# Attention block, ternary gated FFN, causal attention, int8 linear layer

A Trainium2 kernel in raw Bass, and a series of changes to it. Each change is traced through the code, then its result is given.

The kernel runs two halves of 512 rows through layer norms, a three-head attention, a ternary gated FFN, a sixteen-head causal attention and an int8 linear layer. Each engine has its own instruction stream, and named semaphores are the only order between the streams. The causal attention loops over eight pairs of heads with four windows each; the tensor engine projects, scores, transposes and attends, the scalar engine takes the high halves and exponentials, the vector engine the maxima, reciprocals and low halves, and Pool normalises PR. In this loop the eight PSUM banks are reused by role: 0 and 1 for projections, 2 and 3 for scores, 4 and 5 for transposed probabilities, 6 for attended values and 7 for output projections. The int8 layer quantises each half, transposes it through PSUM into XQT, multiplies, rescales on the vector engine and stores one tile per output DMA.

## The inputs

The reference program's inputs, by name, type and shape:

~~~text
L0_attn_x: float32 [2, 512, 256]
L0_attn_Wq: float32 [3, 256, 256]
L0_attn_Wk: float32 [3, 256, 256]
L0_attn_Wv: float32 [3, 256, 256]
L0_attn_fc_w: float32 [256, 256]
L0_attn_fc_b: float32 [256]
L0_ffn_W_up: float32 [1024, 256]
L0_ffn_W_gate: float32 [1024, 256]
L0_ffn_W_down: float32 [256, 1024]
L1_attn_W_Q: float32 [16, 256, 128]
L1_attn_W_K: float32 [16, 256, 128]
L1_attn_W_V: float32 [16, 256, 128]
L1_attn_W_O: float32 [16, 128, 256]
L1_attn_b_Q: float32 [16, 128]
L1_attn_b_K: float32 [16, 128]
L1_attn_b_V: float32 [16, 128]
L1_attn_b_O: float32 [256]
L1_ffn_weight: float32 [256, 256]
L1_ffn_bias: float32 [256]
~~~

## The kernel

This version passes the check below. Parts that the changes do not touch are left out, as marked.

~~~python
from contextlib import ExitStack
import concourse.bass as bass
from concourse import mybir
F32 = mybir.dt.float32
F32R = mybir.dt.float32r
BF16 = mybir.dt.bfloat16
ALU = mybir.AluOpType
ACT = mybir.ActivationFunctionType
AX = mybir.AxisListType
RADD = bass.bass_isa.ReduceOp.add
P = 128
D = 256
KD = D // P
HALVES = 2
SEQ = 512
CT = SEQ // P
TILES = HALVES * CT
EPS = 1e-5
H0 = 3
DE = 1024
ECH = DE // P
FFN_STEPS = HALVES * ECH
H1 = 16
DH = 128
PAIRS = H1 // 2
WINDOWS = 2 * H1
QSCALE = float(1.0 / (DH ** 0.5))
MASKED = -1e30
W_COLS = KD * 2 * DH
PACK = 4 * W_COLS + 6
QMAX = 127.0
QMIN = -128.0
ROUND = 1.5 * 2.0 ** 23
def build(nc, x, wq0, wk0, wv0, fcT, fcb, wupT, wgateT, wdownT, pack1, bo1, qw, qb, out):
    ctx = ExitStack()
    with ctx:
        def sb(name, shape, dt=F32, where=ctx):
            return where.enter_context(nc.sbuf_tensor(name, shape, dt))
        def sem(name):
            return ctx.enter_context(nc.semaphore(name))
        X = sb("X", [P, TILES, D])
        XN = sb("XN", [P, CT, D])
        XT_hi = sb("XT_hi", [P, KD, HALVES * SEQ], F32R)
        XT_lo = sb("XT_lo", [P, KD, HALVES * SEQ], F32R)
        ident = sb("ident", [P, P])
        ident_b = sb("ident_b", [P, P], BF16)
        ones = sb("ones", [P, P])
        causal = sb("causal", [P, P], BF16)
        neg_half = sb("neg_half", [P, CT])
        fcb_bc = sb("fcb_bc", [P, D])
        bo_bc = sb("bo_bc", [P, D])
        qb_bc = sb("qb_bc", [P, D])
        ws_bc = sb("ws_bc", [P, D])
        wqT = sb("wqT", [P, KD, D], BF16)
        ln_st = sb("ln_st", [P, CT, 6])
        ln_mv = sb("ln_mv", [P, CT, 2])
        ln_ve = sb("ln_ve", [P, CT])
        ln_rs = sb("ln_rs", [P, CT])
        T_up = sb("T_up", [P, KD, DE], F32R)
        T_gate = sb("T_gate", [P, KD, DE], F32R)
# ... lines 61 to 100 left out
        SIL = sb("SIL", [P, 3, SEQ])
        HID = sb("HID", [P, 3, SEQ])
# ... lines 103 to 110 left out
        PR = sb("PR", [P, CT, SEQ])
# ... lines 112 to 121 left out
        XQ1 = sb("XQ1", [P, CT, D])
        XQ2 = sb("XQ2", [P, CT, D])
        XQ_b = sb("XQ_b", [P, CT, D], BF16)
        XQT = sb("XQT", [P, CT, KD, P], BF16)
        Yq = sb("Yq", [P, CT, D])
        OUT = sb("OUT", [P, TILES, D])
        bank = [ctx.enter_context(nc.psum_tensor(f"bank{i}", [P, 512], F32)) for i in range(8)]
        ld_x = [sem(f"ld_x{b}") for b in range(HALVES)]
        ld_qk0, ld_v0, ld_bias, ld_qw = sem("ld_qk0"), sem("ld_v0"), sem("ld_bias"), sem("ld_qw")
        ld_w = [sem(f"ld_w{i}") for i in range(3)]
        ld_pack = sem("ld_pack")
        st_out = sem("st_out")
        pool_step, consts = sem("pool_step"), sem("consts")
        ln_stats, ln_aggr, ln_var = sem("ln_stats"), sem("ln_aggr"), sem("ln_var")
        ln_rstd, ln_norm = sem("ln_rstd"), sem("ln_norm")
        xt_psum, xt_hi, xt_lo = sem("xt_psum"), sem("xt_hi"), sem("xt_lo")
        x_biased, x_added = sem("x_biased"), sem("x_added")
        qw_step, qw_diag = sem("qw_step"), sem("qw_diag")
        pj0_psum, pj0_hi, pj0_done = sem("pj0_psum"), sem("pj0_hi"), sem("pj0_done")
        s0_psum, s0_max, s0_exp = sem("s0_psum"), sem("s0_max"), sem("s0_exp")
        e0_hi, e0_lo, r0 = sem("e0_hi"), sem("e0_lo"), sem("r0")
        o0_psum = sem("o0_psum")
        t_abs, t_sum, t_step, t_neg, t_ready = (sem(n) for n in ("t_abs", "t_sum", "t_step", "t_neg", "t_ready"))
        up_psum, gate_psum, silu_done, prod_done = (sem(n) for n in ("up_psum", "gate_psum", "silu_done", "prod_done"))
        hid_hi, hid_lo, down_done = sem("hid_hi"), sem("hid_lo"), sem("down_done")
        wa_hi, wa_dve, wa_pool = sem("wa_hi"), sem("wa_dve"), sem("wa_pool")
        wb_dve, wb_pool = sem("wb_dve"), sem("wb_pool")
        pj_psum, pj_hi, pj_lo = sem("pj_psum"), sem("pj_hi"), sem("pj_lo")
        s_psum, s_max, s_exp, s_rec, p_norm = (sem(n) for n in ("s_psum", "s_max", "s_exp", "s_rec", "p_norm"))
        t_psum, pt_hi, t_free = sem("t_psum"), sem("pt_hi"), sem("t_free")
        z_psum, z_hi, z_free = sem("z_psum"), sem("z_hi"), sem("z_free")
        o_psum, o_free = sem("o_psum"), sem("o_free")
        q_step, q_ready, qt_psum, qt_done, y_psum, y_scaled, y_done = (
            sem(n) for n in ("q_step", "q_ready", "qt_psum", "qt_done", "y_psum", "y_scaled", "y_done"))
        block = ctx.enter_context(nc.Block())
        LN_BANKS = {0: (0, 1), 1: (6, 7), 2: (0, 1), 3: (0, 1), 4: (0, 1), 5: (4, 5)}
        GF_USES = 2 * H0
        WS_USE, WQT_USE = GF_USES, GF_USES + 1
        def y_use(s, j):
            return GF_USES + 2 + (j if s == 0 else 2 + 6 * (s - 1) + CT + j)
        def v_use(s, m):
            return GF_USES + 4 + 6 * s + m
        def pj0_bank(use):
            return bank[3 + use % 3]
        def q_bank(t):
            return bank[3 * (t % 2)][:].bitcast(BF16)
        def split_mm(pe, dst, a_hi, a_lo, b_hi, b_lo, first, last, share=False):
            pe.matmul(dst, a_hi, b_hi, start=first, stop=False, skip_group_check=share)
            pe.matmul(dst, a_hi, b_lo, start=False, stop=False, skip_group_check=share)
            return pe.matmul(dst, a_lo, b_hi, start=False, stop=last, skip_group_check=share)
        def half_cols(b, c=0, n=CT):
            return slice(b * SEQ + c * P, b * SEQ + (c + n) * P)
        @block.sync
        def _(sp):
            sp.dma_start(X[:, 0:CT, :], x[0].rearrange("(c p) d -> p c d", p=P)).then_inc(ld_x[0], 16)
            sp.dma_start(X[:, CT:TILES, :], x[1].rearrange("(c p) d -> p c d", p=P)).then_inc(ld_x[1], 16)
            sp.dma_start(Wv_sb[:], wv0.rearrange("h (k p) e -> p (h k) e", p=P)).then_inc(ld_v0, 16)
            sp.dma_start(fcT_sb[:], fcT.rearrange("(k p) o -> p k o", p=P)).then_inc(ld_v0, 16)
            for i, w in enumerate((wupT, wgateT)):
                sp.dma_start(wraw[:, i, :].rearrange("p (k e) -> p k e", k=KD),
                             w.rearrange("(k p) e -> p k e", p=P)).then_inc(ld_w[i], 16)
            sp.dma_start(wraw[:, 2, :].rearrange("p (k d) -> p k d", k=ECH),
                         wdownT.rearrange("(k p) d -> p k d", p=P)).then_inc(ld_w[2], 16)
            sp.dma_start(stage[:], pack1[0]).then_inc(ld_pack, 16)
            with sp.Fori(1, PAIRS) as p:
                sp.wait_ge(wb_dve, p)
                sp.wait_ge(wb_pool, p)
                sp.dma_start(stage[:], pack1[p]).then_inc(ld_pack, 16)
            for b in range(HALVES):
                for c in range(CT):
                    t = CT * b + c
                    sp.wait_ge(y_done, t + 1)
                    sp.dma_start(out[b, c * P:(c + 1) * P, :], OUT[:, t, :]).then_inc(st_out, 16)
            sp.wait_ge(st_out, 16 * TILES)
        @block.tensor
        def _(pe):
            def layernorm_turn(k):
                b = k % 2
                b0, b1 = LN_BANKS[k]
                for c in range(CT):
                    pe.wait_ge(ln_norm, CT * k + c + 1)
                    for j, bk in enumerate((b0, b1)):
                        mm = pe.transpose(bank[bk][:, c * P:(c + 1) * P], XN[:, c, j * P:(j + 1) * P], ident[:])
                mm.then_inc(xt_psum, 1)
            pe.wait_ge(consts, 1)
            for g in range(GF_USES):
                h = g % H0
                pe.wait_ge(*((ld_qk0, 32) if g < H0 else (ld_v0, 32)))
                if g >= 3:
                    pe.wait_ge(pj0_done, g - 2)
# ... lines 212 to 246 left out
            def scores0(s, m):
                b, h = divmod(s, H0)
                i = CT * s + m
                if i >= 3:
                    pe.wait_ge(s0_exp, i - 2)
                for k in range(KD):
                    mm = split_mm(pe, bank[i % 3][:], XT_hi[:, k, half_cols(b, m, 1)], XT_lo[:, k, half_cols(b, m, 1)],
                                  Y_hi[:, k, :], Y_lo[:, k, :], k == 0, k == KD - 1)
                mm.then_inc(s0_psum, 1)
# ... lines 256 to 329 left out
            for q in range(FFN_STEPS - 2, FFN_STEPS):
                down(q)
                if q == FFN_STEPS - 2:
                    layernorm_turn(4)
            def project_qk(w, ww, which):
                b, h = divmod(ww % 4, 2)
                use3 = 3 * ww + which
                pe.wait_ge(pj_lo, 3 * w + which - 1)
                for k in range(KD):
                    cols = slice(h * DH, (h + 1) * DH)
                    mm = split_mm(pe, bank[use3 % 2][:], W_hi[:, which, k, cols], W_lo[:, which, k, cols],
                                  XT_hi[:, k, half_cols(b)], XT_lo[:, k, half_cols(b)], k == 0, k == KD - 1)
                mm.then_inc(pj_psum, 1)
            def project_v(w, ww):
                b, part = divmod(ww % 4, 2)
                use3 = 3 * ww + 2
                pe.wait_ge(pj_lo, 3 * w + 1)
                for i in range(2):
                    c = 2 * part + i
                    for k in range(KD):
                        mm = split_mm(pe, bank[use3 % 2][:, i * 2 * DH:(i + 1) * 2 * DH],
                                      XT_hi[:, k, half_cols(b, c, 1)], XT_lo[:, k, half_cols(b, c, 1)],
                                      W_hi[:, 2, k, :], W_lo[:, 2, k, :], k == 0, k == KD - 1)
                mm.then_inc(pj_psum, 1)
            def scores(w, ww, c):
                slot = ww % 2
                if c == 0:
                    pe.wait_ge(pj_lo, 3 * w + 2)
                if not (isinstance(w, int) and w == 0 and c < 2):
                    pe.wait_ge(s_exp, 4 * w + c - 1)
                n = max((c + 1) * P, 2 * P)
                dst = bank[2 + c % 2]
                cols = slice(c * P, (c + 1) * P)
                pe.matmul(dst[:, 0:n], Q_hi[:, slot, cols], K_hi[:, slot, 0:n], start=True, stop=False)
                pe.matmul(dst[:, cols], ident_b[:], causal[:], start=False, stop=False, skip_group_check=True)
                pe.matmul(dst[:, 0:n], Q_hi[:, slot, cols], K_lo[:, slot, 0:n], start=False, stop=False)
                pe.matmul(dst[:, 0:n], Q_lo[:, slot, cols], K_hi[:, slot, 0:n], start=False,
                          stop=True).then_inc(s_psum, 1)
            def turn(w, c):
                pe.wait_ge(p_norm, 4 * w + c + 1)
                pe.wait_ge(t_free, 4 * w + c + 1)
                for j in range(c + 1):
                    mm = pe.transpose(bank[4 + c % 2][:, j * P:(j + 1) * P], PR[:, c, j * P:(j + 1) * P], ident[:])
                mm.then_inc(t_psum, 1)
            def attend(w, ww, p):
                b, h = divmod(ww, 2)
                pe.wait_ge(t_free, 4 * w + 6)
                pe.wait_ge(z_free, w + 1)
                if h == 0:
                    pe.wait_ge(pj_lo, 12 * p + 6 * (b + 1))
                for j in range(CT):
                    q0 = min(j * P, SEQ - 2 * P)
                    v = (slice(None), CT * b + j, slice(h * DH, (h + 1) * DH))
                    mm = split_mm(pe, bank[6][:, q0:SEQ], V_hi[v], V_lo[v], PT_hi[:, j, q0:SEQ], PT_lo[:, j, q0:SEQ],
                                  j == 0, j == CT - 1, share=True)
                mm.then_inc(z_psum, 1)
            def project_out(p, b):
                pe.wait_ge(wb_dve, p + 1)
                pe.wait_ge(wb_pool, p + 1)
                pe.wait_ge(z_free, 4 * p + 2 * b + 3)
                for r in range(2):
                    pe.wait_ge(o_free, 4 * p + 2 * b + r + 1)
                    for i in range(2):
                        cols = slice((2 * r + i) * P, (2 * r + i + 1) * P)
                        for h in range(2):
                            mm = split_mm(pe, bank[7][:, i * D:(i + 1) * D], Z_hi[:, h, cols], Z_lo[:, h, cols],
                                          WO_hi[:, h, :], WO_lo[:, h, :], h == 0, h == 1)
                    mm.then_inc(o_psum, 1)
            def pair(p, last):
                for ww in range(4):
                    w = 4 * p + ww
                    ahead = not (last and ww >= 2)
                    for c in range(CT):
                        turn(w, c)
                        if not (last and ww == 3):
                            scores(w + 1, ww + 1, c)
                    if ahead:
                        if ww == 2:
                            pe.wait_ge(wa_dve, p + 2)
                            pe.wait_ge(wa_pool, p + 2)
                        project_qk(w + 2, ww + 2, 0)
                    attend(w, ww, p)
                    if ahead:
                        project_qk(w + 2, ww + 2, 1)
                        project_v(w + 2, ww + 2)
                    if ww % 2 == 1:
                        project_out(p, ww // 2)
                    if last and ww == 3:
                        int8_linear(0)
            def int8_linear(b):
                for c in range(CT):
                    t = CT * b + c
                    pe.wait_ge(q_ready, t + 1)
                    if t >= 2:
                        pe.wait_ge(qt_done, t - 1)
                    turned = q_bank(t)
                    for k in range(KD):
                        mm = pe.transpose(turned[:, k * P:(k + 1) * P],
                                          XQ_b[:, c, k * P:(k + 1) * P], ident_b[:])
                    mm.then_inc(qt_psum, 1)
                for c in range(CT):
                    t = CT * b + c
                    pe.wait_ge(qt_done, t + 1)
                    if t >= 2:
                        pe.wait_ge(y_scaled, t - 1)
                    for k in range(KD):
                        mm = pe.matmul(bank[1 + t % 2][:, 0:D], XQT[:, c, k, :], wqT[:, k, :],
                                       start=(k == 0), stop=(k == KD - 1))
                    mm.then_inc(y_psum, 1)
            pe.wait_ge(wa_dve, 1)
            pe.wait_ge(wa_pool, 1)
            pe.wait_ge(xt_lo, 10)
            for w in range(2):
# ... lines 443 to 465 left out
        def _(act):
# ... lines 467 to 469 left out
            for dst, row in ((fcb_bc, fcb), (bo_bc, bo1), (qb_bc, qb)):
                act.dma_start(dst[:], row.rearrange("(a d) -> a d", a=1).to_broadcast([P, D])).then_inc(ld_bias, 16)
            def layernorm_hi(k):
                b = k % 2
                act.wait_ge(xt_psum, k + 1)
                for j, bk in enumerate(LN_BANKS[k]):
                    act.copy(XT_hi[:, j, half_cols(b)], bank[bk][:]).then_inc(xt_hi, 1)
            for g in range(GF_USES):
                act.wait_ge(pj0_psum, g + 1)
                act.mul(GF_hi[:, g, :, :].rearrange("p k e -> p (k e)"), pj0_bank(g)[:],
                        1.0 / D ** 0.5 if g < H0 else 1.0 / H0).then_inc(pj0_hi, 1)
            layernorm_hi(0)
            layernorm_hi(1)
            def y_hi(s):
                for j in range(KD):
                    use = y_use(s, j)
                    act.wait_ge(pj0_psum, use + 1)
                    act.copy(Y_hi[:, j, :], pj0_bank(use)[:]).then_inc(pj0_hi, 1)
            y_hi(0)
            for s in range(HALVES * H0):
                def exp0(m):
                    i = CT * s + m
                    act.wait_ge(s0_max, i + 1)
                    if s > 0:
                        act.wait_ge(e0_lo, CT * (s - 1) + m + 1)
                    act.activation(E0[:, m, :], bank[i % 3][:], ACT.Exp, bias=nmax0[:, m:m + 1], scale=1.0,
                                   accum_out=sum0[:, m:m + 1]).then_inc(s0_exp, 1)
                def v_hi(m):
                    use = v_use(s, m)
                    act.wait_ge(pj0_psum, use + 1)
                    act.wait_ge(r0, CT * s + m + 1)
                    act.activation(V0_hi[:, m, :], pj0_bank(use)[:, 0:D], ACT.Copy,
                                   scale=rec0[:, m:m + 1]).then_inc(pj0_hi, 1)
# ... lines 503 to 510 left out
            def silu(q):
                act.wait_ge(up_psum, q + 1)
                if q >= 3:
                    act.wait_ge(prod_done, q - 2)
                act.activation(SIL[:, q % 3, :], bank[2 + q % 2][:], ACT.Silu, scale=tscale[:, 0:1]).then_inc(silu_done, 1)
            def hidden_hi(q):
                act.wait_ge(prod_done, q + 1)
                if q >= 3:
                    act.wait_ge(down_done, q - 2)
                act.copy(HID_hi[:, q % 3, :], HID[:, q % 3, :]).then_inc(hid_hi, 1)
            layernorm_hi(2)
            act.wait_ge(t_step, 2)
# ... lines 523 to 529 left out
            layernorm_hi(4)
            def project_hi(w, ww, which):
                b, h = divmod(ww % 4, 2)
                use3 = 3 * ww + which
                act.wait_ge(pj_psum, 3 * w + which + 1)
                src = bank[use3 % 2][:]
                if which == 2:
                    t0 = CT * b + 2 * h
                    ins = act.copy(V_hi[:, t0:t0 + 2, :].rearrange("p t e -> p (t e)"), src)
                else:
                    dst = (Q_hi, K_hi)[which][:, ww % 2, :]
                    ins = act.activation(dst, src, ACT.Identity, bias=bqk[:, 2 * which + h:2 * which + h + 1], scale=1.0)
                ins.then_inc(pj_hi, 1)
            def exp1(w, c):
                act.wait_ge(s_max, 4 * w + c + 1)
                act.activation(PR[:, c, 0:(c + 1) * P], bank[2 + c % 2][:, 0:(c + 1) * P], ACT.Exp,
                               bias=nmax1[:, c:c + 1], scale=1.0, accum_out=sum1[:, c:c + 1]).then_inc(s_exp, 1)
            def probs_hi(w, c):
                act.wait_ge(t_psum, 4 * w + c + 1)
                act.copy(PT_hi[:, 0:c + 1, c * P:(c + 1) * P],
                         bank[4 + c % 2][:, 0:(c + 1) * P].rearrange("p (j q) -> p j q", q=P)).then_inc(pt_hi, 1)
            def z_high(w, h):
                act.wait_ge(z_psum, w + 1)
                act.activation(Z_hi[:, h, :], bank[6][:], ACT.Identity, bias=bv[:, h:h + 1], scale=1.0).then_inc(z_hi, 1)
            act.wait_ge(wa_dve, 1)
            for w in range(2):
                for which in range(3):
                    project_hi(w, w, which)
            for c in range(CT):
                exp1(0, c)
            layernorm_hi(5)
            act.wait_ge(wb_dve, 1)
            def pair(p, last):
                for ww in range(4):
                    w = 4 * p + ww
                    ahead = not (last and ww >= 2)
                    for c in range(CT):
                        probs_hi(w, c)
                        if not (last and ww == 3):
                            exp1(w + 1, c)
                    if ahead:
                        if ww == 2:
                            act.wait_ge(wa_dve, p + 2)
                        project_hi(w + 2, ww + 2, 0)
                    if ww == 0:
                        act.wait_ge(wb_dve, p + 1)
                    z_high(w, ww % 2)
                    if ahead:
                        project_hi(w + 2, ww + 2, 1)
                        project_hi(w + 2, ww + 2, 2)
            with act.Fori(0, PAIRS - 1) as p:
                pair(p, False)
            pair(PAIRS - 1, True)
            for t in range(TILES):
                act.wait_ge(qt_psum, t + 1)
                c = t % CT
                if t >= CT:
                    act.wait_ge(y_psum, t - CT + 1)
                act.copy(XQT[:, c, :, :].rearrange("p k n -> p (k n)"),
                         q_bank(t)[:, 0:D]).then_inc(qt_done, 1)
        @block.gpsimd
        def _(pool):
            pool.memset(ident[:], 0.0).then_inc(pool_step, 1)
            pool.memset(causal[:], 0.0).then_inc(pool_step, 1)
            pool.memset(ones[:], 1.0).then_inc(pool_step, 1)
            pool.memset(neg_half[:], -0.5).then_inc(pool_step, 1)
            pool.wait_ge(pool_step, 4)
            pool.affine_select(out=ident[:], in_=ident[:], compare_op=ALU.not_equal, fill=1.0, base=0,
                               pattern=[[-1, P]], channel_multiplier=1).then_inc(pool_step, 1)
            pool.affine_select(out=causal[:], in_=causal[:], compare_op=ALU.is_ge, fill=MASKED, base=0,
                               pattern=[[-1, P]], channel_multiplier=1).then_inc(pool_step, 1)
            pool.wait_ge(pool_step, 6)
            pool.tensor_copy(ident_b[:], ident[:]).then_inc(consts, 1)
            def rstd(k):
                pool.wait_ge(ln_var, k + 1)
                pool.tensor_tensor(ln_rs[:], ln_ve[:], neg_half[:], ALU.pow).then_inc(ln_rstd, 1)
            def add_bias(k, bias):
                b = k % 2
                pool.wait_ge(ln_norm, CT * (k + 1))
                for c in range(CT):
                    t = CT * b + c
                    pool.tensor_tensor(X[:, t, :], X[:, t, :], bias[:], ALU.add).then_inc(x_biased, 1)
            rstd(0)
            pool.wait_ge(ld_bias, 48)
            rstd(1)
            add_bias(0, fcb_bc)
            add_bias(1, fcb_bc)
            for s in range(HALVES * H0):
                for m in range(CT):
                    pool.wait_ge(e0_hi, CT * s + m + 1)
                    pool.tensor_tensor(E0_lo[:, m, :], E0[:, m, :], E0_hi[:, m, :], ALU.subtract).then_inc(e0_lo, 1)
                if s == 1:
                    pool.wait_ge(t_abs, 3)
                    nc.gpsimd.partition_all_reduce(w_sum[:], w_abs[:], P, RADD).then_inc(t_sum, 1)
                if s == H0:
                    rstd(2)
            rstd(3)
            def split_a(p):
                pool.wait_ge(wa_hi, 2 * p + 2)
                for i in range(1, 3):
                    last = pool.tensor_tensor(W_lo[:, i, :, :].rearrange("p k e -> p (k e)"),
                                              stage[:, i * W_COLS:(i + 1) * W_COLS],
                                              W_hi[:, i, :, :].rearrange("p k e -> p (k e)"), ALU.subtract)
                last.then_inc(wa_pool, 1)
            def split_b(p):
                pool.wait_ge(wb_dve, p + 1)
                pool.tensor_tensor(WO_lo[:].rearrange("p h o -> p (h o)"), stage[:, 3 * W_COLS:4 * W_COLS],
                                   WO_hi[:].rearrange("p h o -> p (h o)"), ALU.subtract).then_inc(wb_pool, 1)
            split_a(0)
            for q in range(FFN_STEPS):
                pool.wait_ge(hid_hi, q + 1)
                if q >= 3:
                    pool.wait_ge(down_done, q - 2)
                pool.tensor_tensor(HID_lo[:, q % 3, :], HID[:, q % 3, :], HID_hi[:, q % 3, :],
                                   ALU.subtract).then_inc(hid_lo, 1)
                if q == ECH + 1:
                    rstd(4)
                    add_bias(4, bo_bc)
            rstd(5)
            add_bias(5, bo_bc)
            def normalise(w):
                pool.wait_ge(s_rec, w + 1)
                pool.tensor_tensor(PR[:, 0, 0:P], PR[:, 0, 0:P], rec1[:, 0:1].to_broadcast([P, P]),
                                   ALU.mult).then_inc(p_norm, 1)
                for c in range(1, CT):
                    pool.tensor_scalar(PR[:, c, 0:(c + 1) * P], PR[:, c, 0:(c + 1) * P], rec1[:, c:c + 1], 1.0,
                                       ALU.mult, ALU.mult).then_inc(p_norm, 1)
            split_b(0)
            normalise(0)
            def pair(p, last):
                for ww in range(4):
                    if ww == 2 and not last:
                        split_a(p + 1)
                    if not (last and ww == 3):
                        normalise(4 * p + ww + 1)
                    if last and ww == 1:
                        rstd(6)
                        add_bias(6, qb_bc)
                if not last:
                    split_b(p + 1)
# ... lines 670 to 675 left out
        def _(dve):
            def layernorm(k):
                b = k % 2
                tiles = range(CT * b, CT * b + CT)
                for c, t in enumerate(tiles):
                    dve.bn_stats(ln_st[:, c, :], X[:, t, :]).then_inc(ln_stats, 1)
                dve.wait_ge(ln_stats, CT * (k + 1))
                for c in range(CT):
                    dve.bn_aggr(ln_mv[:, c, :], ln_st[:, c, :]).then_inc(ln_aggr, 1)
                dve.wait_ge(ln_aggr, CT * (k + 1))
                dve.tensor_scalar(ln_ve[:], ln_mv[:, :, 1], EPS, None, ALU.add).then_inc(ln_var, 1)
                dve.wait_ge(ln_rstd, k + 1)
                for c, t in enumerate(tiles):
                    dve.tensor_scalar(XN[:, c, :], X[:, t, :], ln_mv[:, c, 0:1], ln_rs[:, c:c + 1],
                                      ALU.subtract, ALU.mult).then_inc(ln_norm, 1)
            def layernorm_lo(k, signal=xt_lo):
                b = k % 2
                for j, bk in enumerate(LN_BANKS[k]):
                    dve.wait_ge(xt_hi, 2 * k + j + 1)
                    dve.tensor_tensor(XT_lo[:, j, half_cols(b)], bank[bk][:], XT_hi[:, j, half_cols(b)],
                                      ALU.subtract).then_inc(signal, 1)
# ... lines 697 to 699 left out
            dve.wait_ge(ld_qw, 16)
            dve.tensor_reduce(qam[:], qw_sb[:], AX.X, ALU.max, apply_absolute_value=True).then_inc(qw_step, 1)
            dve.wait_ge(qw_step, 1)
            dve.tensor_scalar(qws[:], qam[:], 1e-8, 1.0 / QMAX, ALU.max, ALU.mult).then_inc(qw_step, 1)
            dve.wait_ge(qw_step, 2)
            dve.wait_ge(consts, 1)
            dve.reciprocal(qinv[:], qws[:]).then_inc(qw_step, 1)
            for k in range(KD):
                last = dve.tensor_scalar(diag[:, k, :], ident[:], qws[:, k:k + 1], None, ALU.mult)
            last.then_inc(qw_diag, 1)
            dve.wait_ge(qw_step, 3)
            for k in range(KD):
                dve.tensor_scalar(qw_sb[:, k, :], qw_sb[:, k, :], qinv[:, k:k + 1], QMAX, ALU.mult,
                                  ALU.min).then_inc(qw_step, 1)
            dve.wait_ge(qw_step, 5)
            dve.tensor_scalar(qw_sb[:], qw_sb[:], QMIN, ROUND, ALU.max, ALU.add).then_inc(qw_step, 1)
            dve.wait_ge(qw_step, 6)
            dve.tensor_scalar(wq_b[:], qw_sb[:], ROUND, None, ALU.subtract).then_inc(qw_diag, 1)
            for g in range(GF_USES):
                dve.wait_ge(pj0_hi, g + 1)
                dve.scalar_tensor_tensor(GF_lo[:, g, :, :].rearrange("p k e -> p (k e)"), pj0_bank(g)[:],
                                         1.0 / D ** 0.5 if g < H0 else 1.0 / H0,
                                         GF_hi[:, g, :, :].rearrange("p k e -> p (k e)"),
                                         ALU.mult, ALU.subtract).then_inc(pj0_done, 1)
            dve.wait_ge(pj0_psum, WS_USE + 1)
            dve.tensor_copy(ws_bc[:], pj0_bank(WS_USE)[:, 0:D]).then_inc(pj0_done, 1)
# ... lines 726 to 734 left out
            def y_low(s):
                for j in range(KD):
                    use = y_use(s, j)
                    acts[0] += 1
                    dve.wait_ge(pj0_hi, acts[0])
                    dve.tensor_tensor(Y_lo[:, j, :], pj0_bank(use)[:], Y_hi[:, j, :],
                                      ALU.subtract).then_inc(pj0_done, 1)
            def max0(s, m):
                i = CT * s + m
                dve.wait_ge(s0_psum, i + 1)
                dve.tensor_reduce(nmax0[:, m:m + 1], bank[i % 3][:], AX.X, ALU.max, negate=True).then_inc(s0_max, 1)
            def after_exp0(s, m):
                i = CT * s + m
                dve.wait_ge(s0_exp, i + 1)
                dve.reciprocal(rec0[:, m:m + 1], sum0[:, m:m + 1]).then_inc(r0, 1)
                dve.tensor_copy(E0_hi[:, m, :], E0[:, m, :]).then_inc(e0_hi, 1)
            def v_low(s, m):
                use = v_use(s, m)
                acts[0] += 1
                dve.wait_ge(pj0_hi, acts[0])
                dve.scalar_tensor_tensor(V0_lo[:, m, :], pj0_bank(use)[:, 0:D], rec0[:, m:m + 1], V0_hi[:, m, :],
                                         ALU.mult, ALU.subtract).then_inc(pj0_done, 1)
            def ternary_abs(i):
                dve.wait_ge(ld_w[i], 16)
                dve.tensor_reduce(w_abs[:, i:i + 1], wraw[:, i, :], AX.X, ALU.add,
                                  apply_absolute_value=True).then_inc(t_abs, 1)
            def ternary_scales():
                dve.wait_ge(t_sum, 1)
                dve.tensor_scalar(tscale[:], w_sum[:], 1.0 / (DE * D), 1e-8, ALU.mult, ALU.add).then_inc(t_step, 1)
                dve.wait_ge(t_step, 1)
                dve.tensor_scalar(thalf[:], tscale[:], 0.5, None, ALU.mult)
                dve.tensor_scalar(tnhalf[:], tscale[:], -0.5, None, ALU.mult)
                dve.tensor_scalar(gdscale[:], tscale[:, 1:2], tscale[:, 2:3], None, ALU.mult).then_inc(t_step, 1)
            def ternary(i, dst):
                dve.wait_ge(t_step, 2)
                if i > 0:
                    dve.wait_ge(t_ready, i)
                dve.tensor_scalar(tneg[:], wraw[:, i, :], tnhalf[:, i:i + 1], None, ALU.is_lt).then_inc(t_neg, 1)
                dve.wait_ge(t_neg, i + 1)
                dve.scalar_tensor_tensor(dst, wraw[:, i, :], thalf[:, i:i + 1], tneg[:], ALU.is_gt,
                                         ALU.subtract).then_inc(t_ready, 1)
# ... lines 776 to 815 left out
            def load_a(p):
                dve.wait_ge(ld_pack, 16 * p + 16)
                cols = lambda i: slice(i * W_COLS, (i + 1) * W_COLS)
                flat = lambda t, i: t[:, i, :, :].rearrange("p k e -> p (k e)")
                dve.tensor_scalar(flat(W_hi, 0), stage[:, cols(0)], QSCALE, None, ALU.mult).then_inc(wa_hi, 1)
                dve.tensor_copy(flat(W_hi, 1), stage[:, cols(1)])
                dve.tensor_copy(flat(W_hi, 2), stage[:, cols(2)]).then_inc(wa_hi, 1)
                dve.tensor_scalar(bqk[:, 0:2], stage[:, 4 * W_COLS:4 * W_COLS + 2], QSCALE, None, ALU.mult)
                dve.tensor_copy(bqk[:, 2:4], stage[:, 4 * W_COLS + 2:4 * W_COLS + 4])
                dve.wait_ge(wa_hi, 2 * p + 1)
                dve.scalar_tensor_tensor(flat(W_lo, 0), stage[:, cols(0)], QSCALE, flat(W_hi, 0), ALU.mult,
                                         ALU.subtract).then_inc(wa_dve, 1)
            def load_b(p):
                dve.wait_ge(ld_pack, 16 * p + 16)
                dve.tensor_copy(bv[:], stage[:, 4 * W_COLS + 4:4 * W_COLS + 6])
                dve.tensor_copy(WO_hi[:].rearrange("p h o -> p (h o)"),
                                stage[:, 3 * W_COLS:4 * W_COLS]).then_inc(wb_dve, 1)
# ... lines 833 to 838 left out
            for q in range(FFN_STEPS):
# ... lines 840 to 843 left out
                dve.tensor_tensor(HID[:, q % 3, :], bank[4 + q % 2][:], SIL[:, q % 3, :],
                                  ALU.mult).then_inc(prod_done, 1)
                if q == ECH - 2:
                    layernorm_lo(3)
# ... lines 848 to 857 left out
            dve.memset(xam[:], 0.0).then_inc(o_free, 1)
            def project_lo(w, ww, which):
                b, h = divmod(ww % 4, 2)
                use3 = 3 * ww + which
                dve.wait_ge(pj_hi, 3 * w + which + 1)
                src = bank[use3 % 2][:]
                if which == 2:
                    t0 = CT * b + 2 * h
                    flat = lambda t: t[:, t0:t0 + 2, :].rearrange("p t e -> p (t e)")
                    ins = dve.tensor_tensor(flat(V_lo), src, flat(V_hi), ALU.subtract)
                else:
                    hi, lo = ((Q_hi, Q_lo), (K_hi, K_lo))[which]
                    ins = dve.scalar_tensor_tensor(lo[:, ww % 2, :], src, bqk[:, 2 * which + h:2 * which + h + 1],
                                                   hi[:, ww % 2, :], ALU.add, ALU.subtract)
                ins.then_inc(pj_lo, 1)
            def max1(w, c):
                dve.wait_ge(s_psum, 4 * w + c + 1)
                dve.tensor_reduce(nmax1[:, c:c + 1], bank[2 + c % 2][:, 0:(c + 1) * P], AX.X, ALU.max,
                                  negate=True).then_inc(s_max, 1)
            def recip1(w):
                dve.wait_ge(s_exp, 4 * w + 4)
                dve.reciprocal(rec1[:], sum1[:]).then_inc(s_rec, 1)
            def probs_lo(w, c):
                dve.wait_ge(pt_hi, 4 * w + c + 1)
                dve.tensor_tensor(PT_lo[:, 0:c + 1, c * P:(c + 1) * P],
                                  bank[4 + c % 2][:, 0:(c + 1) * P].rearrange("p (j q) -> p j q", q=P),
                                  PT_hi[:, 0:c + 1, c * P:(c + 1) * P], ALU.subtract).then_inc(t_free, 1)
            def z_low(w, h):
                dve.wait_ge(z_hi, w + 1)
                dve.scalar_tensor_tensor(Z_lo[:, h, :], bank[6][:], bv[:, h:h + 1], Z_hi[:, h, :], ALU.add,
                                         ALU.subtract).then_inc(z_free, 1)
            def add_out(p, b):
                for r in range(2):
                    dve.wait_ge(o_psum, 4 * p + 2 * b + r + 1)
                    rows = X[:, CT * b + 2 * r:CT * b + 2 * r + 2, :].rearrange("p t d -> p (t d)")
                    dve.tensor_tensor(rows, bank[7][:], rows, ALU.add).then_inc(o_free, 1)
# ... lines 894 to 897 left out
            project_lo(0, 0, 2)
            for which in range(3):
                project_lo(1, 1, which)
            for c in range(CT):
                max1(0, c)
            recip1(0)
            load_b(0)
            layernorm_lo(5, t_free)
            dve.wait_ge(x_biased, 2 * TILES)
            def pair(p, last):
                for ww in range(4):
                    w = 4 * p + ww
                    ahead = not (last and ww >= 2)
                    for c in range(CT):
                        probs_lo(w, c)
                        if not (last and ww == 3):
                            max1(w + 1, c)
                    if ahead:
                        project_lo(w + 2, ww + 2, 0)
                    if not (last and ww == 3):
                        recip1(w + 1)
                    z_low(w, ww % 2)
                    if ahead:
                        project_lo(w + 2, ww + 2, 1)
                        project_lo(w + 2, ww + 2, 2)
                    if ww % 2 == 1:
                        add_out(p, ww // 2)
                    if ww == 1 and not last:
                        load_a(p + 1)
                    if last and ww == 1:
                        dve.wait_ge(o_free, 4 * p + 3)
                        layernorm(6)
                        quantise(0)
                if not last:
                    load_b(p + 1)
            def quantise(b):
                n = 5 * b
                if b == 1:
                    dve.wait_ge(y_scaled, CT)
                dve.wait_ge(ln_norm, CT * (7 + b))
                dve.tensor_reduce(xam[:], XN[:], AX.X, ALU.max, apply_absolute_value=True).then_inc(q_step, 1)
                dve.wait_ge(q_step, n + 1)
                dve.tensor_scalar(xs[:], xam[:], 1.0 / QMAX, 1e-12, ALU.mult, ALU.max).then_inc(q_step, 1)
                dve.wait_ge(q_step, n + 2)
                dve.reciprocal(xinv[:], xs[:]).then_inc(q_step, 1)
                dve.wait_ge(q_step, n + 3)
                for c in range(CT):
                    last = dve.tensor_scalar(XQ1[:, c, :], XN[:, c, :], xinv[:, c:c + 1], QMAX, ALU.mult, ALU.min)
                last.then_inc(q_step, 1)
                dve.wait_ge(q_step, n + 4)
                dve.tensor_scalar(XQ2[:], XQ1[:], QMIN, ROUND, ALU.max, ALU.add).then_inc(q_step, 1)
                dve.wait_ge(q_step, n + 5)
                for c in range(CT):
                    if b == 1 and c == 0:
                        dve.wait_ge(qt_psum, CT)
                    dve.tensor_scalar(XQ_b[:, c, :], XQ2[:, c, :], ROUND, None, ALU.subtract).then_inc(q_ready, 1)
            def dequantise(b):
                for c in range(CT):
                    t = CT * b + c
                    dve.wait_ge(y_psum, t + 1)
                    dve.scalar_tensor_tensor(Yq[:, c, :], bank[1 + t % 2][:, 0:D], xs[:, c:c + 1], ws_bc[:],
                                             ALU.mult, ALU.mult).then_inc(y_scaled, 1)
                for c in range(CT):
                    t = CT * b + c
                    dve.wait_ge(y_scaled, t + 1)
                    dve.wait_ge(x_biased, 2 * TILES + t + 1)
                    dve.tensor_tensor(OUT[:, t, :], Yq[:, c, :], X[:, t, :], ALU.add).then_inc(y_done, 1)
            with dve.Fori(0, PAIRS - 1) as p:
                pair(p, False)
            pair(PAIRS - 1, True)
            dequantise(0)
            dve.wait_ge(o_free, 4 * PAIRS + 1)
            layernorm(7)
            quantise(1)
            dequantise(1)
def kernel(**inputs):
    import numpy as np
    import concourse.bacc as bacc
    from concourse.bass_utils import run_bass_kernel_spmd
    def arr(name):
        return np.ascontiguousarray(inputs[name])
    def by_pair(w):
        w = w.reshape(PAIRS, 2, KD, P, DH).transpose(0, 3, 2, 1, 4)
        return w.reshape(PAIRS, P, W_COLS)
# ... lines 982 to 995 left out
    aps = [nc.dram_tensor(n, a.shape, mybir.dt.from_np(a.dtype), kind="ExternalInput").ap() for n, a in arrays.items()]
    out = nc.dram_tensor("out", (HALVES, SEQ, D), F32, kind="ExternalOutput").ap()
# ... lines 998 to 1000 left out
~~~

## The check

Each version is built for the chip and then run in the instruction-level simulator with its race detector on. The run must end, and the outputs must be finite and agree with the reference within bounds. A version can fail by a data race (a PSUM bank conflict among them), a semaphore race, a deadlock, NaN or inf, wrong values, a read of memory that it has not written, or a refusal by the build. The simulator fills memory that was never written with NaN and refuses most reads of bytes that still belong to an earlier tile.

## Change 1, to the kernel above

This one passes the check and is taken as given; a later change starts from it.

~~~diff
--- before.py
+++ after.py
@@ -154,6 +154,14 @@
         q_step, q_ready, qt_psum, qt_done, y_psum, y_scaled, y_done = (
             sem(n) for n in ("q_step", "q_ready", "qt_psum", "qt_done", "y_psum", "y_scaled", "y_done"))
         block = ctx.enter_context(nc.Block())
+        ORDER = [("T", 0), ("T", 1), ("S", 0), ("T", 2), ("S", 1), ("T", 3), ("Q", 0), ("S", 2), ("A", 0),
+                 ("S", 3), ("K", 1), ("V", 2), ("O", 0)]
+        def window_work(ww, last):
+            ahead = not (last and ww >= 2)
+            for kind, c in ORDER:
+                if (kind in "QKV" and not ahead) or (kind == "S" and last and ww == 3) or (kind == "O" and ww % 2 == 0):
+                    continue
+                yield kind, c
         LN_BANKS = {0: (0, 1), 1: (6, 7), 2: (0, 1), 3: (0, 1), 4: (0, 1), 5: (4, 5)}
         GF_USES = 2 * H0
         WS_USE, WQT_USE = GF_USES, GF_USES + 1
~~~

## Change 2, on top of change 1

~~~diff
--- before.py
+++ after.py
@@ -406,24 +406,24 @@
             def pair(p, last):
                 for ww in range(4):
                     w = 4 * p + ww
-                    ahead = not (last and ww >= 2)
-                    for c in range(CT):
-                        turn(w, c)
-                        if not (last and ww == 3):
+                    if ww == 2 and not last:
+                        pe.wait_ge(wa_dve, p + 2)
+                        pe.wait_ge(wa_pool, p + 2)
+                    for kind, c in window_work(ww, last):
+                        if kind == "T":
+                            turn(w, c)
+                        elif kind == "S":
                             scores(w + 1, ww + 1, c)
-                    if ahead:
-                        if ww == 2:
-                            pe.wait_ge(wa_dve, p + 2)
-                            pe.wait_ge(wa_pool, p + 2)
-                        project_qk(w + 2, ww + 2, 0)
-                    attend(w, ww, p)
-                    if ahead:
-                        project_qk(w + 2, ww + 2, 1)
-                        project_v(w + 2, ww + 2)
-                    if ww % 2 == 1:
-                        project_out(p, ww // 2)
-                    if last and ww == 3:
-                        int8_linear(0)
+                        elif kind == "A":
+                            if last and ww == 3:
+                                int8_linear(0)
+                            attend(w, ww, p)
+                        elif kind == "V":
+                            project_v(w + 2, ww + 2)
+                        elif kind == "O":
+                            project_out(p, ww // 2)
+                        else:
+                            project_qk(w + 2, ww + 2, c)
             def int8_linear(b):
                 for c in range(CT):
                     t = CT * b + c
@@ -570,31 +570,32 @@
             def pair(p, last):
                 for ww in range(4):
                     w = 4 * p + ww
-                    ahead = not (last and ww >= 2)
-                    for c in range(CT):
-                        probs_hi(w, c)
-                        if not (last and ww == 3):
-                            exp1(w + 1, c)
-                    if ahead:
-                        if ww == 2:
-                            act.wait_ge(wa_dve, p + 2)
-                        project_hi(w + 2, ww + 2, 0)
                     if ww == 0:
                         act.wait_ge(wb_dve, p + 1)
-                    z_high(w, ww % 2)
-                    if ahead:
-                        project_hi(w + 2, ww + 2, 1)
-                        project_hi(w + 2, ww + 2, 2)
+                    if ww == 2 and not last:
+                        act.wait_ge(wa_dve, p + 2)
+                    for kind, c in window_work(ww, last):
+                        if kind == "T":
+                            probs_hi(w, c)
+                        elif kind == "S":
+                            exp1(w + 1, c)
+                        elif kind == "A":
+                            if last and ww == 3:
+                                int8_turned(0)
+                            z_high(w, ww % 2)
+                        elif kind != "O":
+                            project_hi(w + 2, ww + 2, c)
+            def int8_turned(b):
+                for c in range(CT):
+                    t = CT * b + c
+                    act.wait_ge(qt_psum, t + 1)
+                    if b > 0:
+                        act.wait_ge(y_psum, t - CT + 1)
+                    act.copy(XQT[:, c, :, :].rearrange("p k n -> p (k n)"), q_bank(t)[:, 0:D]).then_inc(qt_done, 1)
             with act.Fori(0, PAIRS - 1) as p:
                 pair(p, False)
             pair(PAIRS - 1, True)
-            for t in range(TILES):
-                act.wait_ge(qt_psum, t + 1)
-                c = t % CT
-                if t >= CT:
-                    act.wait_ge(y_psum, t - CT + 1)
-                act.copy(XQT[:, c, :, :].rearrange("p k n -> p (k n)"),
-                         q_bank(t)[:, 0:D]).then_inc(qt_done, 1)
+            int8_turned(1)
         @block.gpsimd
         def _(pool):
             pool.memset(ident[:], 0.0).then_inc(pool_step, 1)
@@ -915,21 +916,21 @@
             def pair(p, last):
                 for ww in range(4):
                     w = 4 * p + ww
-                    ahead = not (last and ww >= 2)
-                    for c in range(CT):
-                        probs_lo(w, c)
-                        if not (last and ww == 3):
+                    for kind, c in window_work(ww, last):
+                        if kind == "T":
+                            probs_lo(w, c)
+                        elif kind == "S":
                             max1(w + 1, c)
-                    if ahead:
-                        project_lo(w + 2, ww + 2, 0)
-                    if not (last and ww == 3):
-                        recip1(w + 1)
-                    z_low(w, ww % 2)
-                    if ahead:
-                        project_lo(w + 2, ww + 2, 1)
-                        project_lo(w + 2, ww + 2, 2)
-                    if ww % 2 == 1:
-                        add_out(p, ww // 2)
+                        elif kind == "A":
+                            if last and ww == 3:
+                                dequantise(0)
+                            z_low(w, ww % 2)
+                        elif kind == "O":
+                            add_out(p, ww // 2)
+                        else:
+                            project_lo(w + 2, ww + 2, c)
+                        if (kind == "K" or (last and ww == 2 and kind == "S" and c == CT - 1)):
+                            recip1(w + 1)
                     if ww == 1 and not last:
                         load_a(p + 1)
                     if last and ww == 1:
@@ -973,7 +974,6 @@
             with dve.Fori(0, PAIRS - 1) as p:
                 pair(p, False)
             pair(PAIRS - 1, True)
-            dequantise(0)
             dve.wait_ge(o_free, 4 * PAIRS + 1)
             layernorm(7)
             quantise(1)
~~~

The change makes the tensor, scalar and vector pair functions follow window_work, and moves the first half's int8 work ahead of the last attend. Two things are to be checked: whether every wait in the new order, including recip1 and dequantise(0), is met by work its producer can reach, and whether banks 0 to 3 have been fully read before int8_linear(0) writes them.

All three engines draw from `window_work`: T0, T1, S0, T2, S1, T3, Q, S2, A, S3, K, V, O. `scores(w + 1, ww + 1, c)` needs `s_exp` at 4 * w + c + 3, at most `exp1(w + 1, 1)`, and `attend` needs the four `probs_lo`; these stand earlier in the list. `recip1(w + 1)` needs `exp1(w + 1, 3)` from S3 and is called after K, or after S3 in the last pair's ww = 2, where K is skipped. `load_a(p + 1)`, ending ww = 1, serves the `wa_dve` wait at ww = 2 and, through `wa_hi` and Pool's `split_a(p + 1)`, the `wa_pool` wait. In window 31 `int8_turned(0)` and `dequantise(0)` stand ahead of `z_high` and `z_low`, so `qt_done` and `y_scaled` rise without `attend`; `quantise(0)` ran after ww = 1.

Banks 0 and 1 last held window 31's projections. `attend` of window 30 waits for `pj_lo` at 12 * 7 + 12 = 96, which is all 3 * 32 reads. Banks 2 and 3 last held window 31's scores. `max1`, `exp1` at `s_exp` 128, `recip1(31)` and `normalise(31)` lead to the `p_norm` 125 that `turn(31, 0)` waits for. Both waits precede `int8_linear(0)` on the tensor engine.

Verdict: it passes the check.

Result: the version passed the check.

## Change 3, to the kernel above

~~~diff
--- before.py
+++ after.py
@@ -163,8 +163,6 @@
             return GF_USES + 4 + 6 * s + m
         def pj0_bank(use):
             return bank[3 + use % 3]
-        def q_bank(t):
-            return bank[3 * (t % 2)][:].bitcast(BF16)
         def split_mm(pe, dst, a_hi, a_lo, b_hi, b_lo, first, last, share=False):
             pe.matmul(dst, a_hi, b_hi, start=first, stop=False, skip_group_check=share)
             pe.matmul(dst, a_hi, b_lo, start=False, stop=False, skip_group_check=share)
@@ -420,11 +418,11 @@
                 for c in range(CT):
                     t = CT * b + c
                     pe.wait_ge(q_ready, t + 1)
-                    if t >= 2:
-                        pe.wait_ge(qt_done, t - 1)
-                    turned = q_bank(t)
+                    if c == 0 and b == 1:
+                        pe.wait_ge(qt_done, CT)
+                    turned = bank[0][:].bitcast(BF16)
                     for k in range(KD):
-                        mm = pe.transpose(turned[:, k * P:(k + 1) * P],
+                        mm = pe.transpose(turned[:, c * D + k * P:c * D + (k + 1) * P],
                                           XQ_b[:, c, k * P:(k + 1) * P], ident_b[:])
                     mm.then_inc(qt_psum, 1)
                 for c in range(CT):
@@ -586,7 +584,7 @@
                 if t >= CT:
                     act.wait_ge(y_psum, t - CT + 1)
                 act.copy(XQT[:, c, :, :].rearrange("p k n -> p (k n)"),
-                         q_bank(t)[:, 0:D]).then_inc(qt_done, 1)
+                         bank[0][:].bitcast(BF16)[:, c * D:(c + 1) * D]).then_inc(qt_done, 1)
         @block.gpsimd
         def _(pool):
             pool.memset(ident[:], 0.0).then_inc(pool_step, 1)
~~~

The change removes q_bank and places a half's four int8 transposes side by side in bank[0], with one qt_done wait before the second half. Two things are to be checked: whether the scalar engine's copies from bank[0] are safe beside transposes of later tiles into that bank, and whether waiting for qt_done to reach CT protects all of bank[0] before the second half overwrites it.

`turned` is now `bank[0]` for every tile, and tile t occupies BF16 columns `c * D` to `(c + 1) * D`. Within the first half the tensor engine waits only for `q_ready`, which `quantise(0)` has raised to 4 back at the last pair's ww = 1. Nothing makes it wait for `qt_done` between c = 0 and c = 3. The scalar engine's copy of tile 0 waits for `qt_psum` at 1, which orders it behind tile 0's two transposes alone. The transposes of tiles 1 to 3 then write bank 0 on all 128 partitions with no order against that read. The columns are disjoint, but the Trainium skill (PSUM — Partial Sum Buffer) states that two engines may not access one bank in the same 32-partition quadrant at once, whichever bytes they touch, and that a colliding read returns wrong data.

Before the second half, `pe.wait_ge(qt_done, CT)` counts four copies, one per tile of the first half, and later tiles follow it in the tensor stream. The y matmuls use banks 1 and 2. That boundary is covered; tile 0's copy against the later transposes of its own half is the race.

Verdict: it fails with a data race.

Result: the version failed with a data race.

~~~text
PsumBankConflict: PSUM bank conflict (core 0): Activation READ(bank0) and the earlier PE WRITE(bank0) both use PSUM bank 0, partitions 0-31, and nothing orders them: the earlier instruction is PE instruction #3358 and engine Activation is only synchronized with PE instructions through #3352. Two engines may not access one 2048-byte PSUM bank within the same 32-partition quadrant at the same time, reads included and whether or not their bytes overlap (here partitions 0-127 on PE and 0-127 on Activation): the bank is one single-ported RAM per partition and the hardware does not arbitrate. On trn2 the NEFF runs to completion and NRT reports TRAINIUM_NC_ERROR_TYPE_PSUM_COLLISION (NRT_EXEC_COMPLETED_WITH_ERR, code 1004), a colliding read can return corrupted data and a colliding Activation or DVE write is mostly dropped; measured for every pairing of a PE write, an Activation read or write and a DVE read or write in one block, clean across quadrants and across banks. Order the two with a semaphore wait, or put them on different banks. (neuron-cc's scheduler fences such pairs, in a pass concourse does not run; Tile serializes the accesses to each PSUM bank.)
[cut]
~~~

## Change 4, on top of change 2

~~~diff
--- before.py
+++ after.py
@@ -45,7 +45,9 @@
         ident = sb("ident", [P, P])
         ident_b = sb("ident_b", [P, P], BF16)
         ones = sb("ones", [P, P])
-        causal = sb("causal", [P, P], BF16)
+        ident_r = sb("ident_r", [P, P], F32R)
+        causal = sb("causal", [P, 3 * P], F32R)
+        causal_raw = sb("causal_raw", [P, 3 * P])
         neg_half = sb("neg_half", [P, CT])
         fcb_bc = sb("fcb_bc", [P, D])
         bo_bc = sb("bo_bc", [P, D])
@@ -131,7 +133,7 @@
         ld_w = [sem(f"ld_w{i}") for i in range(3)]
         ld_pack = sem("ld_pack")
         st_out = sem("st_out")
-        pool_step, consts = sem("pool_step"), sem("consts")
+        pool_step, consts, masks = sem("pool_step"), sem("consts"), sem("masks")
         ln_stats, ln_aggr, ln_var = sem("ln_stats"), sem("ln_aggr"), sem("ln_var")
         ln_rstd, ln_norm = sem("ln_rstd"), sem("ln_norm")
         xt_psum, xt_hi, xt_lo = sem("xt_psum"), sem("xt_hi"), sem("xt_lo")
@@ -369,7 +371,9 @@
                 dst = bank[2 + c % 2]
                 cols = slice(c * P, (c + 1) * P)
                 pe.matmul(dst[:, 0:n], Q_hi[:, slot, cols], K_hi[:, slot, 0:n], start=True, stop=False)
-                pe.matmul(dst[:, cols], ident_b[:], causal[:], start=False, stop=False, skip_group_check=True)
+                m0 = max(c - 1, 0) * P
+                pe.matmul(dst[:, m0:m0 + 2 * P], ident_r[:], causal[:, P:3 * P] if c == 0 else causal[:, 0:2 * P],
+                          start=False, stop=False, skip_group_check=True)
                 pe.matmul(dst[:, 0:n], Q_hi[:, slot, cols], K_lo[:, slot, 0:n], start=False, stop=False)
                 pe.matmul(dst[:, 0:n], Q_lo[:, slot, cols], K_hi[:, slot, 0:n], start=False,
                           stop=True).then_inc(s_psum, 1)
@@ -599,16 +603,18 @@
         @block.gpsimd
         def _(pool):
             pool.memset(ident[:], 0.0).then_inc(pool_step, 1)
-            pool.memset(causal[:], 0.0).then_inc(pool_step, 1)
+            pool.memset(causal_raw[:], 0.0).then_inc(pool_step, 1)
             pool.memset(ones[:], 1.0).then_inc(pool_step, 1)
             pool.memset(neg_half[:], -0.5).then_inc(pool_step, 1)
             pool.wait_ge(pool_step, 4)
             pool.affine_select(out=ident[:], in_=ident[:], compare_op=ALU.not_equal, fill=1.0, base=0,
                                pattern=[[-1, P]], channel_multiplier=1).then_inc(pool_step, 1)
-            pool.affine_select(out=causal[:], in_=causal[:], compare_op=ALU.is_ge, fill=MASKED, base=0,
-                               pattern=[[-1, P]], channel_multiplier=1).then_inc(pool_step, 1)
+            pool.affine_select(out=causal_raw[:, P:2 * P], in_=causal_raw[:, P:2 * P], compare_op=ALU.is_ge,
+                               fill=MASKED, base=0, pattern=[[-1, P]], channel_multiplier=1).then_inc(pool_step, 1)
             pool.wait_ge(pool_step, 6)
             pool.tensor_copy(ident_b[:], ident[:]).then_inc(consts, 1)
+            pool.tensor_copy(ident_r[:], ident[:]).then_inc(masks, 1)
+            pool.tensor_copy(causal[:], causal_raw[:]).then_inc(masks, 1)
             def rstd(k):
                 pool.wait_ge(ln_var, k + 1)
                 pool.tensor_tensor(ln_rs[:], ln_ve[:], neg_half[:], ALU.pow).then_inc(ln_rstd, 1)
~~~

The change replaces the BF16 causal mask matmul in scores with an F32R one, 2 * P columns wide, using ident_r and a padded causal, whose copies increment masks. Two things are to be checked: whether the tensor engine's first read of ident_r and causal is ordered after those copies, and whether each c's causal slice puts the triangle on the diagonal block and zeros on the other.

Pool raises `pool_step` by four memsets and two `affine_select` ops, and `pool.wait_ge(pool_step, 6)` precedes the copies into ident_r and causal. No printed line waits for `masks`, and `consts` is raised by the copy ahead of these two. The tensor engine has `pe.wait_ge(wa_pool, 1)` before its window loop, and `scores` at c = 0 waits for `pj_lo`, which follows the projections made there. `wa_pool` rises with the last op of `split_a(0)`, far behind both copies in Pool's stream. By the Trainium skill (GPSIMD Engine Reference) each core finishes its share before starting the next instruction, and an instruction completes when all eight cores have. `wa_pool` at 1 therefore means both copies are complete.

`causal` is three blocks: zeros, the triangle at P to 2 * P, zeros. For c = 0, m0 is 0 and `causal[:, P:3 * P]` puts the triangle on columns 0 to P and zeros on the next block. For c of 1 to 3, m0 is (c - 1) * P and `causal[:, 0:2 * P]` puts zeros on block c - 1 and the triangle on block c. Each target ends within n, which the `start=True` matmul has written.

Verdict: it passes the check.

Result: the version passed the check.
